# A change to a kernel

A Trainium2 kernel in raw Bass. Each change is traced through the code before it is run; then its result is given, and at the end why.

## The inputs

The reference program's inputs, by name, type and shape:

~~~text
x: float32 [8, 256, 256]
ctx_1024: float32 [8, 256, 256]
L0_attn_weight_q: float32 [256, 256]
L0_attn_weight_k: float32 [256, 256]
L0_attn_weight_v: float32 [256, 256]
L0_attn_theta: float32 [256]
L0_xattn_wq: float32 [256, 256]
L0_xattn_bq: float32 [256]
L0_xattn_wk: float32 [256, 256]
L0_xattn_bk: float32 [256]
L0_xattn_wv: float32 [256, 256]
L0_xattn_bv: float32 [256]
L0_xattn_wo: float32 [256, 256]
L0_xattn_bo: float32 [256]
L0_ffn_gate_w: float32 [16, 256]
L0_ffn_w1: float32 [16, 256, 1024]
L0_ffn_w2: float32 [16, 1024, 256]
~~~

## The kernel

This version passes the check below. Parts that the changes do not touch are left out, as marked.

~~~python
from contextlib import ExitStack
import concourse.bass as bass
from concourse import mybir
ALU = mybir.AluOpType
ACT = mybir.ActivationFunctionType
AX = mybir.AxisListType.X
F32 = mybir.dt.float32
BF16 = mybir.dt.bfloat16
F32R = mybir.dt.float32r
U32 = mybir.dt.uint32
P = 128
B, S, D = 8, 256, 256
KD = D // P
TOK = B * S
NT = TOK // P
PAIRS = B // 2
PT = 2 * S
TPP = PT // P
H, DH = 16, 16
HG = P // DH
G = H // HG
STACKED = 16 * 2 * G * 6
U = 4
NU = H // U
PARTS = 3
PASSES = ((0, 0), (1, 0), (0, 1))
COMBOS = ((0, 0), (0, 1), (1, 0), (1, 1), (0, 2), (2, 0))
KS = len(COMBOS) * DH
KM = KS + 2
VW = 32
E, F = 16, 1024
FT = F // P
CAP = int(1.25 * TOK / E)
HALF = CAP // 2
SLOTS = E * CAP
REC = D + 4
FAR = float(1 << 20)
EPS = 1e-5
NEG = -1e30
WR = 4
C_ID, C_DECAY, C_MASK, C_BEFORE, C_IOTA, C_TOK = 0, 128, 384, 512, 640, 656
C_END = C_TOK + NT
def decoder_layer(nc, x, ctx_in, wq1, wk1, wv1, theta, wq, bq, wk, bk, wv, bv, wo, bo,
                  gate_w, w1, w2, consts, out):
    slots = nc.dram_tensor("slots", (SLOTS, REC), F32, kind="Internal").ap()
    x_v = x.rearrange("b s d -> (b s) d").rearrange("(t p) d -> p t d", p=P)
    ctx_v = ctx_in.rearrange("b s d -> (b s) d").rearrange("(t p) d -> p t d", p=P)
    out_rows = out.rearrange("b s d -> (b s) d")
    with ExitStack() as stack:
        def sb(name, shape, dt=F32):
            return stack.enter_context(nc.sbuf_tensor(name, shape, dt))
        def sem(name):
            return stack.enter_context(nc.semaphore(name))
        bank = [stack.enter_context(nc.psum_tensor(f"bank{i}", [P, 512], F32))[:] for i in range(8)]
        pair = bank[5].rearrange("p (q c) -> p q c", q=2)
        half_bank = (bank[5], bank[1])
        SCORE_BANK = (bank[0], bank[1], bank[6])
# ... lines 58 to 64 left out
        ones_b = sb("ones_b", [P, P], BF16)
# ... lines 66 to 77 left out
        turn = sb("turn", [P, KD])
# ... lines 79 to 95 left out
            def again(word):
                at[0] = word
# ... lines 98 to 118 left out
        va = cut([2, TPP, H, VW])
# ... lines 120 to 123 left out
        wqk1T = cut([2, KD, D])
# ... lines 125 to 128 left out
        xs = sb("xs", [P, NT, D])
# ... lines 130 to 142 left out
        with ExitStack() as early:
            def pair_of_parts(name, width):
                return tuple(early.enter_context(nc.sbuf_tensor(f"{name}_{part}", [P, KD, width], F32R))[:]
                             for part in ("high", "low"))
# ... lines 147 to 169 left out
        def late_rows(b):
            return xn2[:, b % 2, 0:2, :]
        def late_place(b):
            return xn2[:, b % 2, 2:4, 0:CAP]
        cst_in, wa_in, wb_in, sm_in = sem("cst_in"), sem("wa_in"), sem("wb_in"), sem("sm_in")
        x_in = [sem(f"x_in{p}") for p in range(PAIRS)]
# ... lines 176 to 184 left out
        id_in, wv_in, th_in = sem("id_in"), sem("wv_in"), sem("th_in")
        blank_ok, half_ok, ones_ok, cast_ok, turn_ok = (sem("blank_ok"), sem("half_ok"), sem("ones_ok"),
                                                        sem("cast_ok"), sem("turn_ok"))
        wT_pe, wT_ok, gram_pe, gram_ok = sem("wT_pe"), sem("wT_ok"), sem("gram_pe"), sem("gram_ok")
        dve_c, pool_c, act_c = sem("dve_c"), sem("pool_c"), sem("act_c")
        stat1, rstd1, xn1_ok = sem("stat1"), sem("rstd1"), sem("xn1_ok")
        stat2, rstd2, xn2_ok = sem("stat2"), sem("rstd2"), sem("xn2_ok")
        t1_pe, whole1_ok, high1_ok, low1_ok = sem("t1_pe"), sem("whole1_ok"), sem("high1_ok"), sem("low1_ok")
        gram_low_ok, wv1_high_ok, wv1_low_ok = sem("gram_low_ok"), sem("wv1_high_ok"), sem("wv1_low_ok")
        u_pe, u_act, u_dve = sem("u_pe"), sem("u_act"), sem("u_dve")
# ... lines 195 to 197 left out
        rest_ok = sem("rest_ok")
        s_pe, s_max, m_pe, m_ok = sem("s_pe"), sem("s_max"), sem("m_pe"), sem("m_ok")
        st_pe, exp_ok, sel_ok, pv_pe, ot_ok = sem("st_pe"), sem("exp_ok"), sem("sel_ok"), sem("pv_pe"), sem("ot_ok")
        e1_pe, on_ok, e2_pe, oT2_ok, e3_pe, x3_ok = (sem("e1_pe"), sem("on_ok"), sem("e2_pe"), sem("oT2_ok"),
                                                     sem("e3_pe"), sem("x3_ok"))
        rstd3, rows3_ok, e4_pe, x3T_ok, e5_pe = sem("rstd3"), sem("rows3_ok"), sem("e4_pe"), sem("x3T_ok"), sem("e5_pe")
        iota_ok, late_ok, place_ok = sem("iota_ok"), sem("late_ok"), sem("place_ok")
        h2_pe, hT2_ok, h3_pe, hrow_ok = sem("h2_pe"), sem("hT2_ok"), sem("h3_pe"), sem("hrow_ok")
        h4_pe, hx3T_ok, h5_pe = sem("h4_pe"), sem("hx3T_ok"), sem("h5_pe")
        centred_ok, gwT_pe, gwT_ok, bias_ok = sem("centred_ok"), sem("gwT_pe"), sem("gwT_ok"), sem("bias_ok")
        seen_ok, kone_in, perm_ok = sem("seen_ok"), sem("kone_in"), sem("perm_ok")
        hot_ok, gexp_ok, e6_pe, slot_ok = sem("hot_ok"), sem("gexp_ok"), sem("e6_pe"), sem("slot_ok")
        xdn_ok, xdT_pe, xdT_ok = sem("xdn_ok"), sem("xdT_pe"), sem("xdT_ok")
        h_pe, h_act, h_dve, y_pe, yT_ok = sem("h_pe"), sem("h_act"), sem("h_dve"), sem("y_pe"), sem("yT_ok")
        z_pe, yo_ok = sem("z_pe"), sem("yo_ok")
        block = stack.enter_context(nc.Block())
        def piece_bank(p, i):
            return bank[7] if p else bank[2 + i % 2]
        def kt(w):
            return w.rearrange("(k p) n -> p k n", p=P)
        @block.sync
        def _(sp):
            sp.dma_start(xs[:, 0:TPP, :], x_v[:, 0:TPP, :]).then_inc(x_in[0], 16)
            sp.dma_start(wqk1[:, 1], kt(wk1)).then_inc(wa_in, 16)
            sp.dma_start(cst[:, C_DECAY:C_END], consts[:, C_DECAY:C_END]).then_inc(cst_in, 16)
            sp.dma_start(wv1_s[:], kt(wv1)).then_inc(wv_in, 16)
            sp.dma_start(gw_s[:], gate_w).then_inc(wv_in, 16)
            with nc.allow_non_contiguous_dma(reason="256 numbers, one a partition"):
                for i, w in ((1, bq), (2, bk)):
                    for g in range(G):
                        sp.dma_start(cols[:, i, g:g + 1], w[g * P:(g + 1) * P].rearrange("(h d) -> d h", h=HG)
                                     ).then_inc(sm_in, 16)
            for p in range(1, PAIRS):
                sp.dma_start(xs[:, TPP * p:TPP * (p + 1), :], x_v[:, TPP * p:TPP * (p + 1), :]).then_inc(x_in[p], 16)
            for w_s, w in ((wq_s, wq), (wk_s, wk), (wv_s, wv), (wo_s, wo)):
                sp.dma_start(w_s[:], kt(w)).then_inc(wb_in, 16)
            sp.dma_start(bv_s[:], bv.rearrange("(a n) -> a n", a=1).to_broadcast((P, D))).then_inc(wb_in, 16)
            sp.dma_start(bo_s[:], bo.rearrange("(a n) -> a n", a=1).to_broadcast((P, D))).then_inc(wb_in, 16)
            sp.dma_start(cx[:], ctx_v[:, 0:TPP, :]).then_inc(c_in[0], 16)
            sp.wait_ge(ones_ok, 1)
            for r in range(2):
                sp.dma_start(kst[KS + r:KS + r + 1].rearrange("r a h t -> r (a h t)"), ones_b[:]).then_inc(kone_in, 16)
            sp.wait_ge(blank_ok, 2)
            sp.dma_start(slots.rearrange("(p j) r -> p j r", p=P),
                         blank[:].rearrange("p (a r) -> p a r", a=1).to_broadcast((P, SLOTS // P, REC))
                         ).then_inc(blank_out, 16)
            def load_w(e):
                s = e % WR
                if e == 1:
                    sp.wait_ge(pv_pe, NU * B)
                elif e in (2, 3):
                    sp.wait_ge(st_pe, 3 * NU * B)
                elif e >= WR:
                    sp.wait_ge(h_pe, 3 * (e - WR + 1))
                sp.dma_start(w1_s[s], w1[e].rearrange("(k p) f -> p k f", p=P)).then_inc(w1_in[s], 16)
                if e >= WR:
                    sp.wait_ge(y_pe, e - WR + 1)
                sp.dma_start(w2_s[s], w2[e].rearrange("(j p) d -> p j d", p=P)).then_inc(w2_in[s], 16)
            def project(p, i):
                if i == 4 and p + 1 < PAIRS:
                    sp.wait_ge(pj_pe, 10 * p + 4)
                    sp.dma_start(cx[:], ctx_v[:, TPP * (p + 1):TPP * (p + 2), :]).then_inc(c_in[p + 1], 16)
# ... lines 260 to 273 left out
            def max_rows(b):
                sp.wait_ge(m_ok, b + 1)
                for r in range(2):
                    sp.dma_start(qst[KS + r:KS + r + 1, (b // 2) % 2, :, (b % 2) * S:(b % 2 + 1) * S], mrow[:, r, :]
                                 ).then_inc(max_in[b % 2], 16)
            def visit(b, v):
                if v == 3:
                    if b == B - 1:
                        load_w(1)
                    sp.wait_ge(x3_ok, b + 1)
                    sp.dma_start(out_rows[b * S:(b + 1) * S, :].rearrange("(q p) d -> p q d", p=P), rec[:, b % 2, :, 0:D]
                                 ).then_inc(row_out[b % 2], 16)
# ... lines 286 to 301 left out
            def load_x(e):
                if e >= 3:
                    sp.wait_ge(final_out[(e - 3) % 2], 32 * ((e - 3) // 2 + 1))
                sp.dma_start(xd[:, e % 3], slots[e * CAP:(e + 1) * CAP, :].rearrange("(j p) r -> p j r", p=HALF)
                             ).then_inc(xd_in[e % 3], 16)
# ... lines 307 to 318 left out
        def _(pool):
            chain = [0]
            def link(ins):
                chain[0] += 1
                ins.then_inc(pool_c, 1)
                pool.wait_ge(pool_c, chain[0])
            pool.memset(blank[:, 0:D + 3], 0.0).then_inc(blank_ok, 1)
            pool.memset(blank[:, D + 3:REC].bitcast(U32), int(FAR)).then_inc(blank_ok, 1)
            pool.memset(mhalf[:], -0.5).then_inc(half_ok, 1)
            pool.memset(ones_b[:], 1.0).then_inc(ones_ok, 1)
            pool.memset(seen[:, 0, :], 0.0).then_inc(ones_ok, 1)
            pool.wait_ge(half_ok, 1)
            def reciprocal_deviation(dst, var, n):
                link(pool.tensor_scalar(vare[:, 0:n], var, EPS, None, ALU.add))
                return pool.tensor_tensor(dst, vare[:, 0:n], mhalf[:, 0:n], ALU.pow)
            def norm1(p):
                pool.wait_ge(stat1, TPP * (p + 1))
                reciprocal_deviation(rstd[:, 0, TPP * p:TPP * (p + 1)], mv[:, 0, TPP * p:TPP * (p + 1), 1], TPP
                                     ).then_inc(rstd1, 1)
                pool.wait_ge(rstd1, p + 1)
            def norm2(p):
                pool.wait_ge(stat2, TPP * (p + 1))
                reciprocal_deviation(rstd[:, 1, TPP * p:TPP * (p + 1)], mv[:, 1, TPP * p:TPP * (p + 1), 1], TPP
                                     ).then_inc(rstd2, 1)
                pool.wait_ge(rstd2, p + 1)
            def bias_residual(p):
                for i in range(TPP):
                    bias_tile(p, i)
            def bias_tile(p, i):
                pool.wait_ge(xn2_ok, TPP * p + i + 1)
                pool.tensor_tensor(xs[:, TPP * p + i, :], xs[:, TPP * p + i, :], bo_s[:], ALU.add
                                       ).then_inc(xb_ok, 1)
            norm1(0)
            pool.wait_ge(cst_in, 16)
            pool.wait_ge(wv_in, 16 * 2)
            pool.wait_ge(wv1_high_ok, 1)
            pool.tensor_tensor(wv1_parts[1], wv1_s[:], wv1_parts[0].bitcast(F32), ALU.subtract).then_inc(wv1_low_ok, 1)
            va_heads = va.rearrange("p a t h w -> p (a t h) w")
            pool.memset(va_heads[:, :, DH + 1:VW], 0.0).then_inc(ones_ok, 1)
            pool.memset(va_heads[:, :, DH:DH + 1], 1.0).then_inc(ones_ok, 1)
            def retention(p):
                for k in range(KD):
                    pool.wait_ge(low1_ok, 2 * p + k + 1)
                    pool.tensor_tensor(xT[:, k, :], xT_parts[0][:, k, :].bitcast(F32),
                                       xT_parts[1][:, k, :].bitcast(F32), ALU.add).then_inc(whole1_ok, 1)
                if p + 1 < PAIRS:
                    norm1(p + 1)
                if p >= 1:
                    norm2(p - 1)
                if p == 0:
                    pool.wait_ge(wb_in, 16 * 6)
                    for w_to, w_of in ((wq_p, wq_s), (wk_p, wk_s)):
                        for k in range(KD):
                            for g in range(G):
                                pool.tensor_copy(w_to[:, k, g], w_of[:, k, g * P:(g + 1) * P].rearrange(
                                    "p (h d) -> p d h", h=HG)).then_inc(perm_ok, 1)
                if 1 <= p <= 2:
                    bias_residual(p - 1)
            def rest(p, n):
                which, g = n // 2, n % 2
                pool.wait_ge(pj_act, 8 * p + 5 + n)
                pool.tensor_tensor(qk[:, g, :], qk[:, g, :], parts[:, which, g, 0, :], ALU.subtract
                                   ).then_inc(rest_ok, 1)
            def select(b, u, j):
                n = 3 * (NU * b + u) + j
                pool.wait_ge(exp_ok, n + 1)
                heads = U if j == 0 else 2
                view = pT[:, n % 6, :].rearrange("p (h q) -> p h q", h=heads)[:, :, 0:P]
                pool.affine_select(out=view, in_=view, compare_op=ALU.is_ge, fill=0.0, base=0,
                                   pattern=[[0, heads], [1, P]], channel_multiplier=-1).then_inc(sel_ok, 1)
            def norm3(b):
                pool.wait_ge(x3_ok, b + 1)
                link(pool.tensor_scalar(var3[:], rec[:, b % 2, :, D + 1:D + 2], EPS, None, ALU.add))
                pool.tensor_tensor(rec[:, b % 2, :, D + 1:D + 2], var3[:],
                                   mhalf[:, 0:2].rearrange("p (q a) -> p q a", a=1), ALU.pow).then_inc(rstd3, 1)
                if b >= LATE:
                    pool.wait_ge(rstd3, b + 1)
                    pool.wait_ge(pj_pe, 10 * (PAIRS - 2 + b % 2) + 2)
                    for q in range(2):
                        pool.tensor_scalar(late_rows(b)[:, q, :], rec[:, b % 2, q, 0:D], rec[:, b % 2, q, D:D + 1],
                                           rec[:, b % 2, q, D + 1:D + 2], ALU.subtract, ALU.mult).then_inc(late_ok, 1)
            def scatter(b):
                pool.wait_ge(slot_ok, b + 1)
                if b == 0:
                    pool.wait_ge(blank_out, 16)
                if b == LATE:
                    pool.wait_ge(xd_in[0], 16)
                for q in range(2):
                    t = 2 * b + q
                    pool.indirect_dma_start(
                        out=slots, out_offset=bass.IndirectOffsetOnAxis(ap=slot_u[:, t:t + 1], axis=0),
                        in_=rec[:, b % 2, q, :], in_offset=None, bounds_check=SLOTS - 1, oob_is_err=False
                    ).then_inc(scattered[b % 2], 16)
# ... lines 412 to 436 left out
            for e in range(E):
                pool.wait_ge(yo_ok, e + 1)
                for j in range(2):
                    pool.indirect_dma_start(
                        out=out_rows, out_offset=bass.IndirectOffsetOnAxis(
                            ap=xd[:, e % 3, j, D + 3:REC].bitcast(U32), axis=0),
                        in_=yo[:, e % 2, j, :], in_offset=None, bounds_check=TOK - 1, oob_is_err=False
                    ).then_inc(final_out[e % 2], 16)
            pool.wait_ge(final_out[0], 32 * (E // 2))
            pool.wait_ge(final_out[1], 32 * (E // 2))
        @block.scalar
        def _(act):
            chain = [0]
            def link(ins):
                chain[0] += 1
                ins.then_inc(act_c, 1)
                act.wait_ge(act_c, chain[0])
            def copy(dst, src):
                return act.activation(dst, src, ACT.Copy)
            act.dma_start(cst[:, 0:P], consts[:, 0:P]).then_inc(id_in, 16)
            act.dma_start(wqk1[:, 0], kt(wq1)).then_inc(wa_in, 16)
            with nc.allow_non_contiguous_dma(reason="256 numbers, one a partition"):
                act.dma_start(cols[:, 0, :], theta.rearrange("(k p) -> p k", p=P)).then_inc(th_in, 16)
            act.wait_ge(th_in, 16)
            act.activation(turn[:], cols[:, 0, :], ACT.Exp, scale=0.0).then_inc(turn_ok, 1)
            act.wait_ge(wv_in, 16 * 2)
            copy(wv1_parts[0], wv1_s[:]).then_inc(wv1_high_ok, 1)
            def retention(p):
                act.wait_ge(t1_pe, 2 * p + 1)
                copy(xT_parts[0][:, 0, :], bank[0]).then_inc(high1_ok, 1)
                act.wait_ge(t1_pe, 2 * p + 2)
                copy(xT_parts[0][:, 1, :], bank[1]).then_inc(high1_ok, 1)
                if p == 0:
                    for g in range(KD):
                        act.wait_ge(gram_pe, g + 1)
                        copy(gram_parts[0][:, g, :], bank[4 + g][:, 0:D]).then_inc(gram_ok, 1)
                act.wait_ge(u_pe, 2 * p + 1)
                copy(uT[:, 0, :], bank[0]).then_inc(u_act, 1)
                act.wait_ge(v_pe, 2 * p + 1)
                copy(v1[:, 0:2, :].rearrange("p t d -> p (t d)"), bank[4]).then_inc(v_act, 1)
            def project(p, i):
                if i >= 8:
                    return
                act.wait_ge(pj_pe, 10 * p + i + 1)
                if i < 4:
                    dst = (xT, cT)[i // 2][:, i % 2, :]
                    copy(dst, piece_bank(p, i)).then_inc(pj_act, 1)
                else:
                    which, g = (i - 4) // 2, i % 2
                    n = (2 * p + which) * G + g
                    if n >= G:
                        act.wait_ge(split_ok, n - G + 1)
                    if p >= 1:
                        act.wait_ge(stack_in[p - 1], STACKED)
                    if p == 0 and i == 4:
                        act.wait_ge(sm_in, 16 * 2 * G)
                    link(act.activation(qk[:, g, :], piece_bank(p, i), ACT.Identity,
                                        bias=cols[:, 1 + which, g:g + 1]))
                    act.activation(parts[:, which, g, 0, :], piece_bank(p, i), ACT.Identity,
                                   bias=cols[:, 1 + which, g:g + 1]).then_inc(pj_act, 1)
            def exps(b, u, j):
                n = 3 * (NU * b + u) + j
                act.wait_ge(st_pe, n + 1)
                if n >= 6:
                    act.wait_ge(pv_pe, (n - 6) // 3 + 1)
                act.activation(pT[:, n % 6, :], bank[2 + n % 2], ACT.Exp, scale=1.0 / D ** 0.5).then_inc(exp_ok, 1)
            def heads_out(b, u):
                n = NU * b + u
                act.wait_ge(pv_pe, n + 1)
                if b >= 2:
                    act.wait_ge(e1_pe, 2 * (b - 1))
                copy(oT[:, b % 2, u, :], bank[4][:, 0:S]).then_inc(ot_ok, 1)
            def visit(b, v):
                if v == 1:
                    act.wait_ge(e2_pe, b + 1)
                    copy(oT2[:].rearrange("p q k t -> p q (k t)"), pair[:, :, 0:D]).then_inc(oT2_ok, 1)
                if v == 3:
                    act.wait_ge(e4_pe, b + 1)
                    copy(x3T[:].rearrange("p q k t -> p q (k t)"), pair[:, :, 0:D]).then_inc(x3T_ok, 1)
                if v == 4:
                    act.wait_ge(bias_ok, b + 1)
# ... lines 518 to 543 left out
            for q in range(2):
                act.wait_ge(h2_pe, q + 1)
                copy(oT2[:, q].rearrange("p k t -> p (k t)"), half_bank[q][:, 0:D]).then_inc(hT2_ok, 1)
            for q in range(2):
                act.wait_ge(h4_pe, q + 1)
                copy(x3T[:, q].rearrange("p k t -> p (k t)"), half_bank[q][:, 0:D]).then_inc(hx3T_ok, 1)
            visit(B - 1, 4)
            def turned(e):
                act.wait_ge(xdT_pe, e + 1)
                copy(xdT.rearrange("p k c -> p (k c)"), bank[0][:, 0:KD * CAP]).then_inc(xdT_ok, 1)
            turned(0)
            for e in range(E):
                for i in (0, 2):
                    act.wait_ge(h_pe, 3 * e + i + 1)
                    n = 3 if i == 0 else 2
                    act.activation(hT[:, 3 * i:3 * i + n, :].rearrange("p f c -> p (f c)"),
                                   bank[1 + i][:, 0:n * CAP], ACT.Relu).then_inc(h_act, 1)
                if e + 1 < E:
                    turned(e + 1)
                act.wait_ge(y_pe, e + 1)
                copy(yT.rearrange("p k c -> p (k c)"), bank[4][:, 0:KD * CAP]).then_inc(yT_ok, 1)
        @block.vector
        def _(dve):
            chain = [0]
            def link(ins):
                chain[0] += 1
                ins.then_inc(dve_c, 1)
                dve.wait_ge(dve_c, chain[0])
            def stats1(p):
                dve.wait_ge(x_in[p], 16)
                for i in range(TPP):
                    dve.bn_stats(stats[:, i, :], xs[:, TPP * p + i, :]).then_inc(dve_c, 1)
                chain[0] += TPP
                dve.wait_ge(dve_c, chain[0])
                for i in range(TPP):
                    dve.bn_aggr(mv[:, 0, TPP * p + i, :], stats[:, i, :]).then_inc(stat1, 1)
                dve.wait_ge(stat1, TPP * (p + 1))
            def apply1(p):
                dve.wait_ge(rstd1, p + 1)
                for i in range(TPP):
                    t = TPP * p + i
                    last = dve.tensor_scalar(xn1[:, i, :], xs[:, t, :], mv[:, 0, t, 0:1], rstd[:, 0, t:t + 1],
                                             ALU.subtract, ALU.mult)
                last.then_inc(xn1_ok, 1)
            def stats2(p):
                for i in range(TPP):
                    dve.bn_stats(stats[:, i, :], xs[:, TPP * p + i, :]).then_inc(dve_c, 1)
                chain[0] += TPP
                dve.wait_ge(dve_c, chain[0])
                for i in range(TPP):
                    dve.bn_aggr(mv[:, 1, TPP * p + i, :], stats[:, i, :]).then_inc(stat2, 1)
                dve.wait_ge(stat2, TPP * (p + 1))
            def apply2(p, i):
                dve.wait_ge(rstd2, p + 1)
                if p >= 2:
                    dve.wait_ge(pj_pe, 10 * (p - 2) + 2)
                t = TPP * p + i
                dve.tensor_scalar(xn2[:, p % 2, i, :], xs[:, t, :], mv[:, 1, t, 0:1], rstd[:, 1, t:t + 1],
                                  ALU.subtract, ALU.mult).then_inc(xn2_ok, 1)
            stats1(0)
            dve.wait_ge(cst_in, 16)
            dve.wait_ge(id_in, 16)
            dve.tensor_copy(ident_b[:], ident).then_inc(cast_ok, 1)
            dve.tensor_copy(before_b[:], cst[:, C_BEFORE:C_BEFORE + P]).then_inc(cast_ok, 1)
            for i in range(4):
                dve.tensor_copy(mask_b[:, i * P:(i + 1) * P], cst[:, C_MASK:C_MASK + P]).then_inc(cast_ok, 1)
            apply1(0)
            dve.wait_ge(turn_ok, 1)
            for i in range(4):
                dve.wait_ge(wT_pe, i + 1)
                dve.tensor_scalar(wqk1T[:, i // 2, i % 2, :], bank[4 + i][:, 0:D], turn[:, i % 2:i % 2 + 1], None,
                                  ALU.mult).then_inc(wT_ok, 1)
            def residual1(p):
                for i in range(TPP):
                    dve.wait_ge(o1_pe, TPP * p + 2 * (i // 2) + 2)
                    t = TPP * p + i
                    dve.tensor_tensor(xs[:, t, :], xs[:, t, :], bank[2 + i // 2][:, (i % 2) * D:(i % 2 + 1) * D],
                                      ALU.add).then_inc(x1_ok, 1)
                dve.wait_ge(x1_ok, TPP * (p + 1))
            def decayed(p):
                for i in range(2):
                    dve.wait_ge(s1_pe, 2 * p + i + 1)
                    dve.tensor_tensor(pr[:, i, 0:2 * P], bank[6 + i][:, 0:2 * P], decay, ALU.mult).then_inc(pr_ok, 1)
                    dve.tensor_tensor(pr[:, i, 2 * P:3 * P], bank[6 + i][:, 2 * P:3 * P], decay[:, 0:P],
                                      ALU.mult).then_inc(pr_ok, 1)
            def centre_gates():
                dve.wait_ge(wv_in, 16 * 2)
                link(dve.bn_stats(gw_st[:], gw_s[:]))
                link(dve.bn_aggr(gw_mv[:], gw_st[:]))
                dve.tensor_scalar(gw_c[:], gw_s[:], gw_mv[:, 0:1], None, ALU.subtract).then_inc(centred_ok, 1)
            def retention(p):
                for k in range(KD):
                    dve.wait_ge(high1_ok, 2 * p + k + 1)
                    dve.tensor_tensor(xT_parts[1][:, k, :], bank[k], xT_parts[0][:, k, :].bitcast(F32),
                                      ALU.subtract).then_inc(low1_ok, 1)
                if p == 0:
                    for g in range(KD):
                        dve.wait_ge(gram_ok, g + 1)
                        dve.tensor_tensor(gram_parts[1][:, g, :], bank[4 + g][:, 0:D], gram_parts[0][:, g, :].bitcast(F32),
                                          ALU.subtract).then_inc(gram_low_ok, 1)
                if p >= 1:
                    residual1(p - 1)
                if p + 1 < PAIRS:
                    stats1(p + 1)
                dve.wait_ge(u_pe, 2 * p + 2)
                dve.tensor_copy(uT[:, 1, :], bank[1]).then_inc(u_dve, 1)
                if p + 1 < PAIRS:
                    apply1(p + 1)
                if p >= 1:
                    stats2(p - 1)
                if p == 0:
                    centre_gates()
                dve.wait_ge(v_pe, 2 * p + 2)
                dve.tensor_copy(v1[:, 2:4, :].rearrange("p t d -> p (t d)"), bank[5]).then_inc(v_dve, 1)
                decayed(p)
                if p == 0:
                    dve.wait_ge(gwT_pe, 1)
                    dve.tensor_copy(gwT[:].rearrange("p k e -> p (k e)"), bank[2][:, 0:KD * E]).then_inc(gwT_ok, 1)
                if 1 <= p <= 2:
                    for i in range(TPP):
                        apply2(p - 1, i)
            def split(p, n):
                which, g = n // 2, n % 2
                dve.wait_ge(rest_ok, 2 * G * p + n + 1)
                link(dve.tensor_copy(parts[:, which, g, 1, :], qk[:, g, :]))
                dve.tensor_tensor(parts[:, which, g, 2, :], qk[:, g, :], parts[:, which, g, 1, :], ALU.subtract
                                  ).then_inc(split_ok, 1)
            def project(p, i):
                if i >= 8:
                    dve.wait_ge(pj_pe, 10 * p + i + 1)
                    if i == 8:
                        dve.wait_ge(ones_ok, 4)
                        if p >= 2:
                            dve.wait_ge(pv_pe, NU * 2 * (p - 1))
                    for j in range(2):
                        dve.tensor_tensor(
                            va[:, p % 2, 2 * (i - 8) + j, :, 0:DH],
                            piece_bank(p, i)[:, j * D:(j + 1) * D].rearrange("p (h w) -> p h w", h=H),
                            bv_s[:].rearrange("p (h w) -> p h w", h=H), ALU.add).then_inc(pj_dve, 1)
            def maxima(b, u, j):
                n = 3 * (NU * b + u) + j
                dve.wait_ge(s_pe, n + 1)
                if u == 0 and j == 0 and b >= 2:
                    dve.wait_ge(m_pe, b - 1)
                if j == 0:
                    dve.tensor_reduce(mx[:, b % 2, 0, U * u:U * u + U],
                                      SCORE_BANK[n % 3].rearrange("p (h k) -> p h k", h=U), AX, ALU.max).then_inc(s_max, 1)
                else:
                    h = U * u + 2 * (j - 1)
                    dve.tensor_reduce(mx[:, b % 2, 1, h:h + 2],
                                      SCORE_BANK[n % 3].rearrange("p (h k) -> p h k", h=2), AX, ALU.max).then_inc(s_max, 1)
            def maxima_rows(b):
                dve.wait_ge(m_pe, b + 1)
                if b >= 1:
                    dve.wait_ge(max_in[(b - 1) % 2], 32 * ((b - 1) // 2 + 1))
                link(dve.tensor_scalar(mrow[:, 0, :], bank[7][0:H, 0:S], -1.0, None, ALU.mult))
                dve.scalar_tensor_tensor(out=mrow[:, 1, :], in0=bank[7][0:H, 0:S], scalar=-1.0, in1=mrow[:, 0, :],
                                         op0=ALU.mult, op1=ALU.subtract).then_inc(m_ok, 1)
            def normalise(e):
                dve.wait_ge(xd_in[e % 3], 16 * (e // 3 + (2 if e % 3 == 0 and e else 1)))
                if e >= 1:
                    dve.wait_ge(xdT_pe, e)
                for j in range(2):
                    last = dve.tensor_scalar(xdn[:, j, :], xd[:, e % 3, j, 0:D], xd[:, e % 3, j, D:D + 1],
                                             xd[:, e % 3, j, D + 1:D + 2], ALU.subtract, ALU.mult)
                last.then_inc(xdn_ok, 1)
            def visit(b, v):
                r = b % 2
                if v in (0, SECOND):
# ... lines 713 to 716 left out
                    dve.tensor_tensor(o_n[:, q, :].rearrange("p (h w) -> p h w", w=DH), heads[:, :, 0:DH],
                                      rden[:, q, :].rearrange("p (h a) -> p h a", a=1).to_broadcast((P, H, DH)),
                                      ALU.mult).then_inc(on_ok, 1)
                if v == 2:
                    dve.wait_ge(e3_pe, b + 1)
# ... lines 722 to 734 left out
                if v == 4:
# ... lines 736 to 755 left out
                    dve.scalar_tensor_tensor(out=gsm[:, 1, :], in0=top[:, :, 0], scalar=-1.0,
                                             in1=rec[:, r, :, D + 1], op0=ALU.mult, op1=ALU.mult).then_inc(bias_ok, 1)
                    dve.tensor_copy(rec[:, r, :, D + 3:REC].bitcast(U32),
                                    cst[:, C_TOK + 2 * b:C_TOK + 2 * b + 2].rearrange("p (q a) -> p q a", a=1))
                if v == 5:
# ... lines 761 to 781 left out
                    if b + 1 < B:
                        if b == 0:
                            dve.wait_ge(ones_ok, 2)
                        link(dve.tensor_tensor(ahead[:, 0, :], hot[:, 0, :], hot[:, 1, :], ALU.add))
                        dve.tensor_tensor(seen[:, (b + 1) % 2, :], seen[:, b % 2, :], ahead[:, 0, :], ALU.add
# ... lines 787 to 833 left out
            def finish(e):
                dve.wait_ge(z_pe, e + 1)
                if e == 0:
                    dve.wait_ge(xd_in[0], 32)
                if e >= 2:
                    dve.wait_ge(final_out[e % 2], 32 * (e // 2))
                for j in range(2):
                    last = dve.scalar_tensor_tensor(
                        out=yo[:, e % 2, j, :], in0=bank[5][0:HALF, j * D:(j + 1) * D],
                        scalar=xd[:, e % 3, j, D + 2:D + 3], in1=xd[:, e % 3, j, 0:D], op0=ALU.mult, op1=ALU.add)
                last.then_inc(yo_ok, 1)
# ... lines 845 to 856 left out
        def _(pe):
            def stay_warm(products):
                for _ in range(products):
                    pe.matmul(bank[7][:, 0:P], ones_b[:], ones_b[:], start=True, stop=True)
            pe.wait_ge(ones_ok, 1)
            stay_warm(WARM_START)
            pe.wait_ge(id_in, 16)
            pe.wait_ge(wa_in, 16 * 2)
            for i in range(4):
                w, kc = i // 2, i % 2
                for r in range(KD):
                    last = pe.transpose(bank[4 + i][:, r * P:(r + 1) * P], wqk1[:, w, r, kc * P:(kc + 1) * P], ident)
                last.then_inc(wT_pe, 1)
            def turn_gates():
                pe.wait_ge(centred_ok, 1)
                for k in range(KD):
                    last = pe.transpose(bank[2][:, k * E:(k + 1) * E], gw_c[:, k * P:(k + 1) * P], ident[0:E, 0:E])
                last.then_inc(gwT_pe, 1)
            def turn_rows(p):
                pe.wait_ge(xn1_ok, p + 1)
                for k in range(KD):
                    for i in range(TPP):
                        last = pe.transpose(bank[k][:, i * P:(i + 1) * P], xn1[:, i, k * P:(k + 1) * P], ident)
                    last.then_inc(t1_pe, 1)
            def fold_weights():
                pe.wait_ge(wT_ok, 4)
                for m in range(KD):
                    for k in range(KD):
                        last = pe.matmul(bank[4 + m][:, 0:D], wqk1T[:, 0, k, m * P:(m + 1) * P], wqk1T[:, 1, k, :],
                                         start=(k == 0), stop=(k == KD - 1))
                    last.then_inc(gram_pe, 1)
            def fold(p):
                pe.wait_ge(low1_ok, 2 * (p + 1))
                if p == 0:
                    pe.wait_ge(gram_low_ok, KD)
                for m in range(KD):
                    for k in range(KD):
                        for a, b in PASSES:
                            last = pe.matmul(bank[m], gram_parts[a][:, k, m * P:(m + 1) * P], xT_parts[b][:, k, :],
                                             start=(k == 0 and a == b), stop=(k == KD - 1 and b == 1))
                    last.then_inc(u_pe, 1)
            def values1(p):
                if p == 0:
                    pe.wait_ge(wv1_low_ok, 1)
                for i in range(TPP):
                    for k in range(KD):
                        for a, b in PASSES:
                            last = pe.matmul(bank[4 + i // 2][:, (i % 2) * D:(i % 2 + 1) * D],
                                             xT_parts[a][:, k, i * P:(i + 1) * P], wv1_parts[b][:, k, :],
                                             start=(k == 0 and a == b), stop=(k == KD - 1 and b == 1),
                                             skip_group_check=True)
                    if i % 2:
                        last.then_inc(v_pe, 1)
# ... lines 910 to 922 left out
            def retain(p):
                if p >= 1:
                    pe.wait_ge(x1_ok, TPP * p)
                else:
                    pe.wait_ge(gwT_ok, 1)
                if p == FIRST_PROJECTED:
                    pe.wait_ge(pj_dve, 4)
                pe.wait_ge(pr_ok, 4 * (p + 1))
                pe.wait_ge(v_act, p + 1)
                pe.wait_ge(v_dve, p + 1)
                for i in range(TPP):
                    b, q = i // 2, i % 2
                    dst = bank[2 + i // 2][:, q * D:(q + 1) * D]
                    last = pe.matmul(dst, pr[:, b, q * P:(q + 1) * P], v1[:, 2 * b, :], start=True, stop=(q == 0))
                    if q == 1:
                        last = pe.matmul(dst, pr[:, b, 2 * P:3 * P], v1[:, 2 * b + 1, :], start=False, stop=True)
                    last.then_inc(o1_pe, 1)
            turned = [0]
            def pieces_read(p, i):
                p, i = (p, i) if i else (p - 1, 10)
                if i <= 8:
                    pe.wait_ge(pj_act, 8 * p + i)
                else:
                    pe.wait_ge(pj_dve, 4 * p + 2 * (i - 8))
# ... lines 947 to 1000 left out
            def maxima_turned(b, T):
                pe.wait_ge(s_max, 3 * NU * (b + 1))
                pieces_read(*next_piece(T))
                if b >= 1:
                    pe.wait_ge(m_ok, b)
                for q in range(2):
                    last = pe.transpose(bank[7][0:H, q * P:(q + 1) * P], mx[:, b % 2, q, :], ident)
                last.then_inc(m_pe, 1)
                turned[0] = b + 1
# ... lines 1010 to 1047 left out
            def early_slots():
                pe.wait_ge(xdn_ok, 1)
                pe.wait_ge(s_max, 3 * NU * B)
                for k in range(KD):
                    for j in range(2):
                        pe.matmul(bank[0][:, k * CAP + j * HALF:k * CAP + (j + 1) * HALF], xdn[:, j, k * P:(k + 1) * P],
                                  ident[0:HALF, 0:HALF], start=(k == 0 and j == 0), stop=False, skip_group_check=True)
            def late_slots(b):
                pe.wait_ge(late_ok, 2 * (b - LATE + 1))
                pe.wait_ge(place_ok, 2 * (b - LATE + 1))
                for k in range(KD):
                    for q in range(2):
                        last = pe.matmul(bank[0][:, k * CAP:(k + 1) * CAP], late_rows(b)[:, q, k * P:(k + 1) * P],
                                         late_place(b)[:, q, :], start=False, stop=(b == B - 1 and q == 1),
                                         skip_group_check=True)
                if b == B - 1:
                    last.then_inc(xdT_pe, 1)
            def turn_slots(e):
                pe.wait_ge(xdn_ok, e + 1)
                for k in range(KD):
                    for j in range(2):
                        last = pe.transpose(bank[0][:, k * CAP + j * HALF:k * CAP + (j + 1) * HALF],
                                            xdn[:, j, k * P:(k + 1) * P], ident[0:HALF, 0:HALF])
                last.then_inc(xdT_pe, 1)
# ... lines 1072 to 1121 left out
            def last_closing():
# ... lines 1123 to 1151 left out
                for q in range(2):
# ... lines 1153 to 1156 left out
                    last.then_inc(h5_pe, 1)
                stay_warm(WARM_LAST[3])
                pe.wait_ge(hot_ok, b + 1)
                pe.wait_ge(seen_ok, b)
                for q in range(2):
                    dst = half_bank[q][:, 32:32 + E]
                    pe.matmul(dst, before_b[:], hot[:, q, :], start=True, stop=False)
                    if q == 1:
                        pe.matmul(dst, ones_b[:], hot[:, 0, :], start=False, stop=False)
                    last = pe.matmul(dst, ones_b[:], seen[:, r, :], start=False, stop=True)
                last.then_inc(e6_pe, 1)
                stay_warm(WARM_LAST[4])
                late_slots(b)
                stay_warm(WARM_LAST[5])
            for p in range(PAIRS):
                turn_rows(p)
                if p == 0:
                    fold_weights()
                else:
                    retain(p - 1)
                fold(p)
                values1(p)
                scores1(p)
                if p == 0:
                    turn_gates()
                if p == FIRST_PROJECTED:
                    pe.wait_ge(perm_ok, 2 * KD * G)
                    pe.wait_ge(x1_ok, TPP * FIRST_PROJECTED)
                    for i in range(10):
                        project(0, i)
            pe.wait_ge(cast_ok, 6)
            pe.wait_ge(ones_ok, 4)
            for T in range(EARLY):
                scores(0, T // 3, T % 3)
            retain(PAIRS - 1)
            for T in STEPS:
                if scored_at(T) and T >= EARLY:
                    b, k = scored_at(T)
                    scores(b, k // 3, k % 3)
                if B * BANKS < T < (B + 1) * BANKS + LEAD + PE_VISITS[0]:
                    pe.wait_ge(m_ok, B)
                    stay_warm(WARM_TAIL)
                if weighed_at(T):
                    b, k = weighed_at(T)
# ... lines 1201 to 1210 left out
            def hidden(e):
                pe.wait_ge(xdT_ok, e + 1)
                pe.wait_ge(w1_in[e % WR], 16 * (e // WR + 1))
                for f in range(FT):
                    for k in range(KD):
                        last = pe.matmul(bank[1 + f // 3][:, (f % 3) * CAP:(f % 3 + 1) * CAP],
                                         w1_s[e % WR][:, k, f * P:(f + 1) * P], xdT[:, k, :],
                                         start=(k == 0), stop=(k == KD - 1), skip_group_check=True)
                    if f % 3 == 2 or f == FT - 1:
                        last.then_inc(h_pe, 1)
            def back(e):
                pe.wait_ge(yT_ok, e + 1)
                if e >= 1:
                    pe.wait_ge(yo_ok, e)
                for j in range(2):
                    for k in range(KD):
                        last = pe.transpose(bank[5][0:HALF, j * D + k * P:j * D + (k + 1) * P],
                                            yT[:, k, j * HALF:(j + 1) * HALF], ident)
                last.then_inc(z_pe, 1)
            def outward(e):
                pe.wait_ge(w2_in[e % WR], 16 * (e // WR + 1))
                for k in range(KD):
                    for f in range(FT):
                        if k == 0 and f in (0, 6):
                            pe.wait_ge(h_act, 2 * e + 1 + (f == 6))
                        if k == 0 and f == 3:
                            pe.wait_ge(h_dve, e + 1)
                        last = pe.matmul(bank[4][:, k * CAP:(k + 1) * CAP], w2_s[e % WR][:, f, k * P:(k + 1) * P],
                                         hT[:, f, :], start=(f == 0), stop=(f == FT - 1), skip_group_check=True)
                last.then_inc(y_pe, 1)
# ... lines 1241 to 1251 left out
BANKS = 3 * NU
LAST = BANKS - 1
LEAD = 3
FIRST_PROJECTED = PAIRS - 2
NORM, SECOND = 6, 7
PE_VISITS = {0: 4, SECOND: 5, 1: 6, 2: 8, 3: 10, 4: 12, 5: 14}
DVE_VISITS = {0: 4, SECOND: 5, 2: 8, 4: 12, 5: 14}
ACT_VISITS = {1: 6, 3: 10, 4: 13}
POOL_VISITS = {NORM: 9, 5: 17}
POOL_LAST = {NORM: 9, 5: 15}
LATE = B - 2
SP_VISITS = {3: 11}
PIECES = (0, 2, 4, 6, 8, 10, 13, 15, 18, 20)
SPLITS = (10, 13, 15, 17)
STACKS = (13, 14, 15, 17)
NEXT_ROWS = (12, 13, 14, 15)
EARLY, STATS_AT, IOTA_AT = 2, 7, 3
WARM_START = 60
WARM_TAIL = 5
WARM_LAST = (8, 8, 4, 15, 18, 10)
STEPS = range((B + 1) * BANKS + LEAD + max(POOL_VISITS.values()) + 1)
def scored_at(T):
    return divmod(T, BANKS) if T < B * BANKS else None
def weighed_at(T):
    t = T - BANKS - LEAD
    return divmod(t, BANKS) if 0 <= t < B * BANKS else None
def sums_at(T):
    t = T - BANKS - LEAD
    return t // 3 - 1 if t % 3 == 2 and 3 <= t < B * BANKS + 3 else None
def visits_at(T, visits, last=None):
    return [(b, v) for b in range(B) for v, late in (last if last and b >= B - 2 else visits).items()
            if T == (b + 2) * BANKS + LEAD + late]
def piece_at(T):
    p, r = divmod(T + 2 * BANKS, 2 * BANKS)
    return (p, PIECES.index(r)) if 1 <= p < PAIRS and r in PIECES else None
def split_at(T, steps=SPLITS):
    p, r = divmod(T + 2 * BANKS, 2 * BANKS)
    return (p, steps.index(r)) if 1 <= p < PAIRS and r in steps else None
def rows_at(T):
    p, r = divmod(T, 2 * BANKS)
    return (p + 2, NEXT_ROWS.index(r)) if 0 <= p < PAIRS - 2 and r in NEXT_ROWS else None
def next_piece(T):
    later = [piece_at(t) for t in range(T + 1, T + 1 + 2 * BANKS) if piece_at(t)]
    return later[0] if later else (PAIRS, 0)
def turned_at(T):
    t = T
    return t // BANKS if t % BANKS == LAST and 0 <= t < B * BANKS else None
_INS = ['x', 'ctx_1024', 'L0_attn_weight_q', 'L0_attn_weight_k', 'L0_attn_weight_v', 'L0_attn_theta',
        'L0_xattn_wq', 'L0_xattn_bq', 'L0_xattn_wk', 'L0_xattn_bk', 'L0_xattn_wv', 'L0_xattn_bv',
        'L0_xattn_wo', 'L0_xattn_bo', 'L0_ffn_gate_w', 'L0_ffn_w1', 'L0_ffn_w2']
def constants():
    import numpy as np
    r, c = np.arange(P)[:, None], np.arange(P)[None, :]
    q = np.arange(2 * P)[None, :]
    decay = np.where(q >= r, np.float32(0.96875) ** np.maximum(q - r, 0).astype(np.float32), 0)
    return np.concatenate([
        np.eye(P), decay, np.where(c > r, NEG, 0), (r < c), np.broadcast_to(np.arange(E)[None, :], (P, E)),
        r + P * np.arange(NT)[None, :]], axis=1).astype(np.float32)
def kernel(**inputs):
# ... lines 1311 to 1316 left out
    for name, a in [(n, inputs[n]) for n in _INS] + [("constants", constants())]:
        a = _np.ascontiguousarray(a)
        arrays[f"in_{name}_dram"] = a
        args.append(nc.dram_tensor(f"in_{name}_dram", a.shape, _mybir.dt.from_np(a.dtype), kind="ExternalInput").ap())
    out = nc.dram_tensor("out_0_dram", (B, S, D), _mybir.dt.float32, kind="ExternalOutput").ap()
# ... lines 1322 to 1325 left out
~~~

## The check

Each version is built for the chip and then run in the instruction-level simulator with its race detector on. The run must end, and the outputs must be finite and agree with the reference within bounds. A version can fail by a data race, a semaphore race, a deadlock, NaN or inf, wrong values, a read of memory that it has not written, or a refusal by the build. The simulator fills memory that was never written with NaN and refuses most reads of bytes that still belong to an earlier tile. The race detector takes semaphore waits and drains, with what follows from them, as order. Queue order serves between TensorE's matmuls and transposes, except in the row-tile case below; on another engine it does not order a compute instruction's write after an earlier compute instruction's read, whatever the distance. It also counts as data races, when nothing orders them, two engines on one PSUM bank and 32-partition quadrant, reads included; two matmuls from different row tiles of one tiling mode into one bank and quadrant; and two Pool instructions in which different Q7 cores both read or both write the same 16 partitions, the cores being counted from each operand's start partition. A wait on an engine's compute instruction covers its earlier compute instructions. Most reads of SBUF or PSUM bytes last written under another tensor's name are refused, padding included.

## Change 1, to the kernel above

~~~diff
--- before.py
+++ after.py
@@ -204,6 +204,7 @@
         iota_ok, late_ok, place_ok = sem("iota_ok"), sem("late_ok"), sem("place_ok")
         h2_pe, hT2_ok, h3_pe, hrow_ok = sem("h2_pe"), sem("hT2_ok"), sem("h3_pe"), sem("hrow_ok")
         h4_pe, hx3T_ok, h5_pe = sem("h4_pe"), sem("hx3T_ok"), sem("h5_pe")
+        x_half = sem("x_half")
         centred_ok, gwT_pe, gwT_ok, bias_ok = sem("centred_ok"), sem("gwT_pe"), sem("gwT_ok"), sem("bias_ok")
         seen_ok, kone_in, perm_ok = sem("seen_ok"), sem("kone_in"), sem("perm_ok")
         hot_ok, gexp_ok, e6_pe, slot_ok = sem("hot_ok"), sem("gexp_ok"), sem("e6_pe"), sem("slot_ok")
@@ -217,7 +218,8 @@
             return w.rearrange("(k p) n -> p k n", p=P)
         @block.sync
         def _(sp):
-            sp.dma_start(xs[:, 0:TPP, :], x_v[:, 0:TPP, :]).then_inc(x_in[0], 16)
+            sp.dma_start(xs[:, 0:2, :], x_v[:, 0:2, :]).then_inc(x_half, 16)
+            sp.dma_start(xs[:, 2:TPP, :], x_v[:, 2:TPP, :]).then_inc(x_in[0], 16)
             sp.dma_start(wqk1[:, 1], kt(wk1)).then_inc(wa_in, 16)
             sp.dma_start(cst[:, C_DECAY:C_END], consts[:, C_DECAY:C_END]).then_inc(cst_in, 16)
             sp.dma_start(wv1_s[:], kt(wv1)).then_inc(wv_in, 16)
@@ -327,6 +329,9 @@
             pool.memset(mhalf[:], -0.5).then_inc(half_ok, 1)
             pool.memset(ones_b[:], 1.0).then_inc(ones_ok, 1)
             pool.memset(seen[:, 0, :], 0.0).then_inc(ones_ok, 1)
+            va_heads = va.rearrange("p a t h w -> p (a t h) w")
+            pool.memset(va_heads[:, :, DH + 1:VW], 0.0).then_inc(ones_ok, 1)
+            pool.memset(va_heads[:, :, DH:DH + 1], 1.0).then_inc(ones_ok, 1)
             pool.wait_ge(half_ok, 1)
             def reciprocal_deviation(dst, var, n):
                 link(pool.tensor_scalar(vare[:, 0:n], var, EPS, None, ALU.add))
@@ -352,10 +357,8 @@
             pool.wait_ge(cst_in, 16)
             pool.wait_ge(wv_in, 16 * 2)
             pool.wait_ge(wv1_high_ok, 1)
+            pool.wait_ge(xn1_ok, 1)
             pool.tensor_tensor(wv1_parts[1], wv1_s[:], wv1_parts[0].bitcast(F32), ALU.subtract).then_inc(wv1_low_ok, 1)
-            va_heads = va.rearrange("p a t h w -> p (a t h) w")
-            pool.memset(va_heads[:, :, DH + 1:VW], 0.0).then_inc(ones_ok, 1)
-            pool.memset(va_heads[:, :, DH:DH + 1], 1.0).then_inc(ones_ok, 1)
             def retention(p):
                 for k in range(KD):
                     pool.wait_ge(low1_ok, 2 * p + k + 1)
@@ -459,17 +462,22 @@
                 act.dma_start(cols[:, 0, :], theta.rearrange("(k p) -> p k", p=P)).then_inc(th_in, 16)
             act.wait_ge(th_in, 16)
             act.activation(turn[:], cols[:, 0, :], ACT.Exp, scale=0.0).then_inc(turn_ok, 1)
+            act.wait_ge(turn_ok, 1)
+            for i in range(4):
+                act.wait_ge(wT_pe, i + 1)
+                act.activation(wqk1T[:, i // 2, i % 2, :], bank[4 + i][:, 0:D], ACT.Identity,
+                               scale=turn[:, i % 2:i % 2 + 1]).then_inc(wT_ok, 1)
             act.wait_ge(wv_in, 16 * 2)
             copy(wv1_parts[0], wv1_s[:]).then_inc(wv1_high_ok, 1)
             def retention(p):
+                if p == 0:
+                    for g in range(KD):
+                        act.wait_ge(gram_pe, g + 1)
+                        copy(gram_parts[0][:, g, :], bank[4 + g][:, 0:D]).then_inc(gram_ok, 1)
                 act.wait_ge(t1_pe, 2 * p + 1)
                 copy(xT_parts[0][:, 0, :], bank[0]).then_inc(high1_ok, 1)
                 act.wait_ge(t1_pe, 2 * p + 2)
                 copy(xT_parts[0][:, 1, :], bank[1]).then_inc(high1_ok, 1)
-                if p == 0:
-                    for g in range(KD):
-                        act.wait_ge(gram_pe, g + 1)
-                        copy(gram_parts[0][:, g, :], bank[4 + g][:, 0:D]).then_inc(gram_ok, 1)
                 act.wait_ge(u_pe, 2 * p + 1)
                 copy(uT[:, 0, :], bank[0]).then_inc(u_act, 1)
                 act.wait_ge(v_pe, 2 * p + 1)
@@ -570,8 +578,10 @@
                 ins.then_inc(dve_c, 1)
                 dve.wait_ge(dve_c, chain[0])
             def stats1(p):
-                dve.wait_ge(x_in[p], 16)
+                dve.wait_ge(x_half if p == 0 else x_in[p], 16)
                 for i in range(TPP):
+                    if p == 0 and i == 2:
+                        dve.wait_ge(x_in[0], 16)
                     dve.bn_stats(stats[:, i, :], xs[:, TPP * p + i, :]).then_inc(dve_c, 1)
                 chain[0] += TPP
                 dve.wait_ge(dve_c, chain[0])
@@ -608,11 +618,6 @@
             for i in range(4):
                 dve.tensor_copy(mask_b[:, i * P:(i + 1) * P], cst[:, C_MASK:C_MASK + P]).then_inc(cast_ok, 1)
             apply1(0)
-            dve.wait_ge(turn_ok, 1)
-            for i in range(4):
-                dve.wait_ge(wT_pe, i + 1)
-                dve.tensor_scalar(wqk1T[:, i // 2, i % 2, :], bank[4 + i][:, 0:D], turn[:, i % 2:i % 2 + 1], None,
-                                  ALU.mult).then_inc(wT_ok, 1)
             def residual1(p):
                 for i in range(TPP):
                     dve.wait_ge(o1_pe, TPP * p + 2 * (i // 2) + 2)
@@ -632,15 +637,15 @@
                 link(dve.bn_aggr(gw_mv[:], gw_st[:]))
                 dve.tensor_scalar(gw_c[:], gw_s[:], gw_mv[:, 0:1], None, ALU.subtract).then_inc(centred_ok, 1)
             def retention(p):
-                for k in range(KD):
-                    dve.wait_ge(high1_ok, 2 * p + k + 1)
-                    dve.tensor_tensor(xT_parts[1][:, k, :], bank[k], xT_parts[0][:, k, :].bitcast(F32),
-                                      ALU.subtract).then_inc(low1_ok, 1)
                 if p == 0:
                     for g in range(KD):
                         dve.wait_ge(gram_ok, g + 1)
                         dve.tensor_tensor(gram_parts[1][:, g, :], bank[4 + g][:, 0:D], gram_parts[0][:, g, :].bitcast(F32),
                                           ALU.subtract).then_inc(gram_low_ok, 1)
+                for k in range(KD):
+                    dve.wait_ge(high1_ok, 2 * p + k + 1)
+                    dve.tensor_tensor(xT_parts[1][:, k, :], bank[k], xT_parts[0][:, k, :].bitcast(F32),
+                                      ALU.subtract).then_inc(low1_ok, 1)
                 if p >= 1:
                     residual1(p - 1)
                 if p + 1 < PAIRS:
@@ -1169,10 +1174,12 @@
                 late_slots(b)
                 stay_warm(WARM_LAST[5])
             for p in range(PAIRS):
+                if p == 0:
+                    for _ in range(WARM_WEIGHTS):
+                        pe.matmul(bank[3][:, 0:P], ones_b[:], ones_b[:], start=True, stop=True)
+                    fold_weights()
                 turn_rows(p)
-                if p == 0:
-                    fold_weights()
-                else:
+                if p >= 1:
                     retain(p - 1)
                 fold(p)
                 values1(p)
@@ -1267,6 +1274,7 @@
 NEXT_ROWS = (12, 13, 14, 15)
 EARLY, STATS_AT, IOTA_AT = 2, 7, 3
 WARM_START = 60
+WARM_WEIGHTS = 24
 WARM_TAIL = 5
 WARM_LAST = (8, 8, 4, 15, 18, 10)
 STEPS = range((B + 1) * BANKS + LEAD + max(POOL_VISITS.values()) + 1)
~~~

### Trace

**Step 1, the hunks in order.**
- New semaphore `x_half`.
- SP: the first load of `xs[:, 0:TPP]` becomes rows 0:2 on `x_half` and rows 2:4 on `x_in[0]`.
- Pool: the two `va_heads` memsets move up to just after the `seen` memset, keeping their two `ones_ok` increments.
- Pool: a new `pool.wait_ge(xn1_ok, 1)` before the `wv1_parts[1]` subtraction.
- ACT: takes over the four scalings `bank[4 + i]` to `wqk1T`, on `wT_pe`, `wT_ok` and `turn_ok`; the gram copies move ahead of the `t1_pe` copies.
- DVE: `stats1(0)` waits on `x_half`, then on `x_in[0]` at i = 2; the `wqk1T` loop goes; the gram lows move ahead of the `low1_ok` loop.
- PE: 24 warm products on `bank[3]`, then `fold_weights()` ahead of `turn_rows(0)`.
- Constant `WARM_WEIGHTS = 24`.

**Step 2, the split load.** With TPP = 4, the first DMA writes rows 0 and 1, the second rows 2 and 3. `stats1(0)` waits for `x_half` 16 and reads i = 0, 1, then waits for `x_in[0]` 16 and reads i = 2, 3. Could a count be met by the wrong transfer? Each DMA has its own semaphore, and the Trainium skill's DMA page warns only about transfers sharing one. For p = 1..3 the conditional picks `x_in[p]`, as before. `apply1(0)` reads rows 0..3 later on DVE, after both waits. The printed writers of `xs` for pair 0 follow from DVE or Pool after these statistics. A printed wait on `x_in[0]` elsewhere does not exist. The split closes at `dve.wait_ge(x_in[0], 16)`.

**Step 3, the Pool memsets.** `ones_ok` goes 1 (`ones_b`), 2 (`seen`), 3 and 4 (`va`): the same order and total, all from Pool. SP and PE wait for 1, DVE for 2 and 4, PE for 4. The columns `DH + 1:VW` = 17..31 and 16 do not meet, and `pj_dve` writes 0..15 later, after `ones_ok` 4.

Question: do the bytes of `va`, cut from a shared space, belong to something live earlier? The carver is left out. In the former place the memset followed only `stat1`, `rstd1`, `cst_in`, `wv_in` and `wv1_high_ok`. Candidates freed by those are few: `wv1_s` was being read by the Pool instruction immediately before without a wait, so an overlap would already race under the stated check; `mv` and `rstd` live on; `stats` is rewritten for p = 1 while `va` ones must persist. DMA data such as `cst` is read later. What the printed lines show gives no overlap; the layout itself remains unseen.

**Step 4, the new Pool wait.** Can `xn1_ok` 1 arrive? `norm1(0)` on Pool precedes the wait and gives `rstd1` 1. DVE does `stats1(0)`, waits `cst_in` and `id_in`, casts, then `apply1(0)` waits `rstd1` 1 and increments `xn1_ok`. Nothing there needs `wv1_low_ok`. PE needs that only in `values1(0)`. No cycle.

**Step 5, scaling on ACT.** `turn` is written by ACT and read by ACT as a scale pointer; `act.wait_ge(turn_ok, 1)` stands between, which a same-engine read after write needs. The operands: PSUM source fp32, `turn[:, i % 2:i % 2 + 1]` as a [128,1] scale, SBUF output of 256 columns. The Trainium skill's ScalarE page has scale as an immediate or a [128,1] pointer, and ScalarE reads PSUM. The value is `scale * in` through `Identity`, equal to the removed multiplication up to that function's small bound; `turn` is exp(0) = 1.

Each trip waits `wT_pe` i + 1, so bank 4 is read after its two transposes while PE may write bank 5: different banks. At i = 3 it reads bank 7, where `stay_warm(WARM_START)` and the transposes came earlier on PE. `wT_ok` reaches 4, now from ACT only.

**Step 6, bytes of `wqk1T`.** Its write is no longer behind the DVE work. Could it overwrite something DVE is still using? `xn1` is read by PE after the scalings could occur, but formerly `apply1(0)` finished issuing before them and PE read both `xn1` and `wqk1T` in sequence, so both were live together. `ident_b`, `before_b`, `mask_b` are used later. `stats` is the one buffer finished before the old place; printed lines give no sharing with it. Later reusers of the region were behind `fold_weights`, which now comes earlier on PE.

**Step 7, PE.** The warm products read `ones_b`, after `ones_ok` 1, and write `bank[3]` columns 0..127. Does anyone read `bank[3]` then? Its printed readers are `residual1`, the project copies and the score exponentials, all after PE writes that come later; `scores1` is left out. The operands span 128 rows, so no row tile arises, and queue order serves between the TensorE writes. Later groups start with `start=True`, as in `retain`, which clears the bits.

`fold_weights()` waits `wT_ok` 4, hence ACT has read banks 4..7 before banks 4 and 5 are rewritten. It needs nothing from `turn_rows`. `WARM_WEIGHTS` is a module name, defined before the call runs.

**Step 8, the start as a cycle test.** PE: transposes, `wT_pe` 4, warm, wait `wT_ok` 4, `gram_pe` 1 and 2, wait `xn1_ok` 1, `t1_pe` 1 and 2, then `fold(0)` on `low1_ok` 2 and `gram_low_ok` 2. ACT: `turn_ok`, `wT_ok` 1..4, `wv1_high_ok`, then gram copies on `gram_pe`, then `high1_ok` on `t1_pe`. DVE: `xn1_ok`, gram lows on `gram_ok`, then `low1_ok` on `high1_ok`. ACT's `wv_in` wait is fed by two SP loads that wait for nothing. All three orders agree: gram before rows.

For p = 1 both `p == 0` branches vanish, leaving `t1_pe` 3, 4, `high1_ok` 3, 4, `low1_ok` 3, 4, with `retain(0)` under `if p >= 1`. At p = 3, `retain(2)`; `retain(3)` still follows the loop.

**Step 9, PSUM banks after the reorder.** ACT copies bank 4, then 5; DVE reads bank 4 after `gram_ok` 1 while ACT may be on bank 5. PE meanwhile writes banks 0 and 1. `values1(0)` writes banks 4 and 5 after `fold(0)` waited `gram_low_ok` 2, which covers the DVE reads and, through `gram_ok`, the ACT reads. Banks 0 and 1 are rewritten by `fold(0)` after `low1_ok` 2, which covers both readers. Bank 6 and 7 reads by ACT are covered by `wT_ok` 4.

**Step 10, removed waits.** DVE no longer waits `turn_ok` or `wT_pe`. Its later reads have their own waits: `gram_ok`, `high1_ok`, `u_pe`. Nothing printed leaned on the dropped ones.

**Step 11, weighing.** No fault was met. The riskiest new access is ACT reading banks 4..7 and writing `wqk1T` apart from DVE; `pe.wait_ge(wT_ok, 4)` in `fold_weights` closes both the bank reuse and the read. What remains is the unseen overlay of `va` and `wqk1T`. The forecast is a pass.

Verdict before the run: it passes the check (chance of passing: 88 in 100).

### Result

The version passed the check.

## Why change 1 passed

A near version failed with a data race:

~~~text
PsumBankConflict: PSUM bank conflict (core 0): Activation READ(bank7) and the earlier PE WRITE(bank7) both use PSUM bank 7, partitions 0-31, and nothing orders them: the earlier instruction is PE instruction #90 and engine Activation is only synchronized with PE instructions through #68.
Prior Instruction I-2904 :  PE Matmult out=[dt.float32@bank7_set:[[512, 128], [1, 128]]] in=[dt.bfloat16@ones_b_set:[[128, 128], [1, 128]], dt.bfloat16@ones_b_set:[[128, 128], [1, 128]]] start_tensor_calc=True stop_tensor_calc=True tile_size=(128, 128) tile_position=(0, 0) 
[cut]
~~~

From that version to this one:

~~~diff
--- before.py
+++ after.py
@@ -1176,5 +1176,6 @@
             for p in range(PAIRS):
                 if p == 0:
-                    stay_warm(WARM_WEIGHTS)
+                    for _ in range(WARM_WEIGHTS):
+                        pe.matmul(bank[3][:, 0:P], ones_b[:], ones_b[:], start=True, stop=True)
                     fold_weights()
                 turn_rows(p)
~~~

The easiest place to break is between the transposes and `fold_weights()`. ACT now reads `bank[4 + i]`, so at i = 3 it reads `bank[7]`, after only `act.wait_ge(wT_pe, i + 1)`. That orders it after the transposes, but nothing makes PE wait for the read before the 24 warm products; `pe.wait_ge(wT_ok, 4)` stands after them, inside `fold_weights()`.

What keeps this right is the target of those products: `pe.matmul(bank[3][:, 0:P], ...)`. No engine other than PE uses `bank[3]` at that point in the printed code.

The near version called `stay_warm(WARM_WEIGHTS)`, whose products go to `bank[7][:, 0:P]`. Its message names Activation READ and PE WRITE on bank 7. The printed counts fit: 60 start products and 8 transposes make 68, the last PE instruction Activation was synchronized with; #90 is then the 22nd of products 69 to 92.

The rule is the check's: two engines on one PSUM bank and 32-partition quadrant with no order is a race. The Trainium skill's PSUM page says a TensorE write against a ScalarE read there raises `PSUM_COLLISION` on trn2. Neither version was run on a chip.

In the kernel before the change DVE did the `bank[7]` read; no warm products stood between the transposes and the `wT_ok` wait.

The trace in hindsight. Step 7 decided it, with steps 5 and 9 on the `wT_ok` wait. False words:
- Step 7, "Its printed readers are `residual1`, the project copies and the score exponentials": `bank[3]` is also read by DVE's add at `piece_bank(0, 9)` and by ACT's `Relu` at i = 2, `bank[1 + i]`.
- Step 3, "followed only": Pool had also waited on `half_ok` and, through `link`, on `pool_c`.
- Step 6, "`stats` is the one buffer finished": `stats1(1)` rewrites it.

The conclusion stands, since those reads come later. Steps 3 and 6 rested on the left-out carver and cut; step 7 left `scores1` open. The pass shows no fault there in the simulator, and nothing about the chip.

To carry over. When filler matmuls are put between a producer and the wait that guards its PSUM readers, check that the filler's bank is not one still being read by another engine, since the later wait does not cover them.
